# A change to a kernel

A Trainium2 kernel in raw Bass. Each change is traced through the code before it is run; then its result is given, and at the end why.

## The inputs

From the reference program:

~~~python
kernel_name = 'mk_vit_tower_d1_tok_img768_r4_e944db'
~~~

The reference program's inputs, by name, type and shape:

~~~text
x: float32 [64, 4, 96, 96]
L0_tok_ln1_g: float32 [4096]
L0_tok_ln1_b: float32 [4096]
L0_tok_W_proj: float32 [4096, 192]
L0_tok_b_proj: float32 [192]
L0_tok_ln2_g: float32 [192]
L0_tok_ln2_b: float32 [192]
L0_attn_theta: float32 [96]
L0_attn_W_combine: float32 [192, 96]
L0_ffn_router_w: float32 [8, 192]
L0_ffn_Wg: float32 [8, 768, 192]
L0_ffn_Wu: float32 [8, 768, 192]
L0_ffn_Wd: float32 [8, 192, 768]
~~~

## The kernel

This version passes the check below. Parts that the changes do not touch are left out, as marked.

~~~python
import math
from contextlib import ExitStack
import concourse.bass as bass
from concourse import mybir
def vit_tower(nc, x, ln1_g, ln1_b, w_proj, b_proj, ln2_g, ln2_b, theta, w_comb, router,
              w_exp, out, slot_x):
    f32 = mybir.dt.float32
    f16 = mybir.dt.float16
    bf16 = mybir.dt.bfloat16
    i32 = mybir.dt.int32
    u32 = mybir.dt.uint32
    ALU = mybir.AluOpType
    ACT = mybir.ActivationFunctionType
    AX = mybir.AxisListType.X
    TILES, P, KT, TOKX = x.shape
    TOK = TOKX - 1
    ONE_Q = TOK // 32 * 32
    D = w_proj.shape[1]
# ... lines 19 to 22 left out
    SPARE = 128
    NTOK = out.shape[0] - SPARE
    LAST = NTOK - (TILES - 1) * TOK
# ... lines 26 to 33 left out
    E, _, EW = w_exp.shape
# ... lines 35 to 39 left out
    CHUNK = P
    MORE = (2 * NTOK - 1) // CHUNK
    CHUNKS = E + MORE
    ROW = D + (P - D2) + 2
    NP = 8
    PW = EW // NP
    STAGES = 7
    NW = 8
    GROUPS = [(0, 2), (2, 4), (4, 5)]
    EPS = 1e-5
    BIG = 512.0
    MAGIC = 1.5 * 2.0 ** 23
    FULL_TURN = 6.283185
    TWO_PI_A = 6.28125
    TWO_PI_B = 2 * math.pi - TWO_PI_A
    RSQRT_SEED = float(0x5F1FFFF9)
    RSQRT_FIRST = 0.703952253
    RSQRT_BACK = (2.38924456, 3.0 / RSQRT_FIRST ** 2)
    RSQRT_GAIN = 0.5 * (1 + 3.2e-7) * RSQRT_FIRST ** 3
# ... lines 59 to 73 stand in the diff
        return splits_of(n, on_pool(n))
    def spread(ap, dim, n):
        shape = list(ap.shape)
        shape[dim] = n
        return ap.broadcast_to(shape)
    ctx = ExitStack()
    with ctx:
        def sb(name, shape, dt=f32):
            return ctx.enter_context(nc.sbuf_tensor(name, shape, dt))
        def sem(name):
            return ctx.enter_context(nc.semaphore(name))
        experts = sb("experts", [P, E * EW])
        flat = experts[:, :]
        hi_w = flat.bitcast(f16)
        lo_w = flat.bitcast(bf16)
        at = EARLY * EW
        gw = flat[:, at:at + KT * (D + 1)].rearrange("p (k d) -> p k d", k=KT)
        at += KT * (D + 1)
        xbuf = flat[:, at:at + 2 * KT * TOKX].rearrange("p (b k t) -> p b k t", b=2, k=KT)
        at += 2 * KT * TOKX
        GS = 4
        NG = KT // GS
        sq = flat[:, at:at + 2 * GS * TOK].rearrange("p (b k t) -> p b k t", b=2, k=GS)
        at += 2 * GS * TOK
        ssq2 = flat[:, at:at + 2 * GS * TOK].rearrange("p (b k t) -> p b k t", b=2, k=GS)
        at += 2 * GS * TOK
        def carve(size, dt=f32):
            nonlocal at
            at += size
            assert at <= E * EW
            return flat[:, at - size:at].bitcast(dt)
        diff = carve(P, i32)
        part = carve(TOK, i32)
# ... lines 107 to 113 stand in the diff
        home_i = carve(E, i32)
        away_i = carve(E, i32)
        wraw = flat[:, 2 * EW:2 * EW + KT * D].rearrange("p (k d) -> p k d", k=KT)
        stage = sb("stage", [P, STAGES, PW])
        gcol = sb("gcol", [P, KT])
        bcol = sb("bcol", [P, KT])
        ones = sb("ones", [P, P])
        share = sb("share", [P, 1])
        junk = sb("junk", [P, 8])
        ones_b = sb("ones_b", [P, P], bf16)
        ident = sb("ident", [P, P])
        ident_h = sb("ident_h", [P, P], f16)
        before = sb("before", [P, P], bf16)
        mask = sb("mask", [P, 2, TOK], f16)
        c_iota = sb("c_iota", [P, MORE, E])
        home = sb("home", [P, E])
        away = sb("away", [P, E])
        pow8 = sb("pow8", [P, MORE])
# ... lines 132 to 135 left out
        validi = sb("validi", [P, TILES], i32)
# ... lines 137 to 177 left out
        xs = sb("xs", [P, TILES, 2, ROW])
        top = sb("top", [P, TILES, 8])
        logit = sb("logit", [P, TILES, E])
        topi = sb("topi", [P, TILES, 8], u32)
# ... lines 182 to 192 left out
        base = sb("base", [P, E])
        posm = sb("posm", [P, 2, TILES, E])
        posf = sb("posf", [P, 2, TILES])
        posi = sb("posi", [P, 2, TILES], u32)
        cmp = sb("cmp", [P, MORE, E])
        cexp = sb("cexp", [P, MORE])
        word = sb("word", [P, 1])
        wordi = sb("wordi", [P, 1], i32)
        wboth = sb("wboth", [P, 3, TILES, E])
        meta = sb("meta", [P, TILES, E, 3], f16)
        slot_row = sb("slot_row", [P, E], u32)
# ... lines 204 to 210 left out
        xc = reuse_shared(4 * ROW).rearrange("p (j w) -> p j w", j=4)
        x1h = reuse_shared(2 * CHUNK, f16).rearrange("p (j k t) -> p j k t", j=2, k=2)
        x1l = reuse_shared(CHUNK, f16).rearrange("p (j t) -> p j t", j=2)
# ... lines 214 to 218 left out
        slot1 = sb("slot1", [P, CHUNK])
# ... lines 220 to 223 left out
        picks3 = late[:, TILES * PARTS:TILES * (PARTS + 3 * CHUNK)].rearrange("p (b t c) -> p b t c", b=3, t=TILES)
        picks1 = h0[:, :, :].rearrange("p t d -> p (t d)").bitcast(f16)[:, 0:TILES * CHUNK].rearrange("p (t c) -> p t c", t=TILES)
# ... lines 226 to 229 left out
        def pcol(b, off, n, rows=P):
            return ps[0:rows, b * BANK + off:b * BANK + off + n]
# ... lines 232 to 234 left out
            return 3 * BANK if t == 1 else t * 256
        def ssq_at(t):
            return (7 * BANK + 400 if t < 2 else t // 2 * BANK + 500) + t
        def in_group(g, off, n, rows):
            return ps[0:rows, g * BANK + off:g * BANK + off + n]
        LOGITS = BANK - 2 * E
        def embedded(t, off, width):
            return ps[0:TOK, emb_at(t) + off:emb_at(t) + off + width]
        SCRATCH = 468
        def scratch(g, n, off=0):
            return ps[0:TOK, g * BANK + SCRATCH + off:g * BANK + SCRATCH + off + n]
        w_in = [sem(f"w_in{j}") for j in range(NW)]
        first_in = [[sem(f"x{t}_in{j}") for j in range(NW)] for t in range(2)]
        x_in = [[sem(f"x_in{b}{q}") for q in range(XQ)] for b in range(2)]
        gain_in = sem("gain_in")
# ... lines 250 to 256 stand in the diff
        blank_out = sem("blank_out")
        pool_consts = sem("pool_consts")
        vec_consts = sem("vec_consts")
        gw_ready = sem("gw_ready")
        gw_scaled = sem("gw_scaled")
        csum_step = sem("csum_step")
        csum_ready = sem("csum_ready")
        c1_ready = sem("c1_ready")
        c_bcast = sem("c_bcast")
        sq_ready = sem("sq_ready")
        sq_used_pool = sem("sq_used_pool")
        sq_used_vec = sem("sq_used_vec")
        ssq_ready_pool = sem("ssq_ready_pool")
        ssq_done = sem("ssq_done")
        tok_step = sem("tok_step")
# ... lines 272 to 287 left out
        xs_ready = sem("xs_ready")
# ... lines 289 to 303 left out
        scattered = sem("scattered")
# ... lines 305 to 322 left out
        NSTEP = CHUNKS * STEPS
# ... lines 324 to 328 left out
        def wait_added(eng, t, j):
            if j >= 1:
                eng.wait_ge(sq_used_vec if vec_ssq(t) else sq_used_pool, (NG - 1) * (t // 2) + j)
        def squared(t, j):
            return 2 * j + t + 1 if t < 2 else NG * t + j + 1
        def term(t, j):
            return sq[:, t if t < 2 else j % 2]
        def wait_x(eng, t, j):
            if t < 2:
                eng.wait_ge(first_in[t][j], 16)
            else:
                eng.wait_ge(x_in[t % 2][j * XQ // NW], 16 * (t // 2))
        def wait_tok(eng, t, q=XQ - 1):
            eng.wait_ge(tok_step, 2 * q + t + 1 if t < 2 else XQ * t + q + 1)
        def wait_split(eng, n):
            for pool in (True, False):
# ... lines 345 to 360 stand in the diff
        @block.sync
        def _(sp):
            def load_x(t, q):
                ks = slice(q * KT // XQ, (q + 1) * KT // XQ)
                wait_tok(sp, t - 2, q)
                sp.wait_ge(sq_ready, squared(t - 2, (q + 1) * NG // XQ - 1))
                if t < 4:
                    sp.wait_ge(sq_ready, squared(1, (q + 1) * NG // XQ - 1))
                sp.dma_start(xbuf[:, t % 2, ks, :], x[t, :, ks, :]).then_inc(x_in[t % 2][q], 16)
            def load_w(j):
                ks = slice(j * KC, (j + 1) * KC)
                sp.dma_start(wraw[:, ks, :], wsrc[:, ks, :]).then_inc(w_in[j], 16)
            def load_pieces(n0, n1):
                for n in range(n0, n1):
                    e, j = divmod(n, NP)
                    k = n % STAGES
                    if n >= STAGES:
                        sp.wait_ge(split_pool if on_pool(n - STAGES) else split_vec, splits(n - STAGES))
                    sp.dma_start(stage[:, k, :], w_exp[e, :, j * PW:(j + 1) * PW]).then_inc(stage_in[k], 16)
            sp.dma_start(gcol[:, :], ln1_g).then_inc(gain_in, 16)
            sp.dma_start(bcol[:, :], ln1_b).then_inc(bias_in, 16)
            wsrc = w_proj.rearrange("(p k) d -> p k d", p=P)
            for j in range(NW):
                ks = slice(j * KC, (j + 1) * KC)
                load_w(j)
                for t in range(2):
                    sp.dma_start(xbuf[:, t, ks, :], x[t, :, ks, :]).then_inc(first_in[t][j], 16)
            for dst, src in ((theta_b, theta), (bproj_b, b_proj), (ln2g_b, ln2_g), (ln2b_b, ln2_b)):
                sp.dma_start(dst[:, :], spread(src.rearrange("(o n) -> o n", o=1), 0, P)).then_inc(consts_in, 16)
            sp.dma_start(wcomb[:, :], w_comb).then_inc(consts_in, 16)
            sp.dma_start(rt1[:, :], router[0:P, :]).then_inc(consts_in, 16)
            sp.dma_start(rt2[:, :], router[P:D, :]).then_inc(consts_in, 16)
            load_pieces(0, 2)
            load_x(2, 0)
            load_x(3, 0)
            load_pieces(2, 3)
            load_x(2, 1)
            load_x(3, 1)
            load_pieces(3, 4)
            load_x(2, 2)
            load_x(3, 2)
            load_pieces(4, 7)
            load_x(2, 3)
            load_x(3, 3)
            load_pieces(7, 9)
            load_x(4, 0)
            load_pieces(9, 11)
            load_x(4, 1)
            load_x(4, 2)
            load_pieces(11, 13)
# ... lines 411 to 418 stand in the diff
            sp.dma_start(slots[:, :, ROW - 2:ROW - 1].bitcast(i32), spare_row[:, :].rearrange("p (c o) -> p c o", o=1),
                         allow_slow_non_contiguous=True).then_inc(blank_out, 16)
            load_pieces(22, 44)
            sp.wait_ge(xn_ready, len(GROUPS))
# ... lines 423 to 440 stand in the diff
        def _(pool):
            steps = [0]
            def link(ins):
                steps[0] += 1
                ins.then_inc(pchain, 1)
                pool.wait_ge(pchain, steps[0])
            g = nc.gpsimd
            g.memset(ones[:, :], 1.0)
            g.memset(halfpi[:, :], math.pi / 2)
            g.memset(share[:, :], scaled_by(1.0) / KD)
            g.memset(blank[:, :], 0.0)
            g.memset(qv[:, :, :], 0.0)
            link(g.memset(den_sum[:, :, :], 0.0))
            for a in range(HA):
                g.memset(den_sum[:, a, a * DK:(a + 1) * DK], 1.0)
            g.memset(den_sum[:, 0, HA * DK:GROUP], 1.0)
            g.memset(cum[:, :, :], 0.0)
            for c in range(MORE):
                g.memset(pow8[:, c:c + 1], 8.0 ** c)
            link(g.iota(diff[:, :], pattern=[[-1, P]], base=0, channel_multiplier=1))
            for b in range(HB):
                r = slice(32 * b, 32 * b + 32)
                link(g.iota(part[r, :], pattern=[[0, TOK]], base=0, channel_multiplier=1))
                link(g.iota(imgd[r, :, :], pattern=[[1, IMGS], [0, SEQ]], base=0, channel_multiplier=-1))
            g.iota(e1_i[:, :], pattern=[[1, E]], base=1, channel_multiplier=0)
            g.iota(c_iota_i[:, :, :], pattern=[[1, MORE], [0, E]], base=0, channel_multiplier=0)
# ... lines 467 to 473 stand in the diff
                for j in range(j0, j1):
                    pool.wait_ge(sq_ready, squared(t, j))
                    g.tensor_tensor(acc, acc, term(t, j), ALU.add).then_inc(sq_used_pool, 1)
                    wait_added(pool, t, j)
                if j1 == NG:
                    g.tensor_tensor(acc[:, 0:2], acc[:, 0:2], acc[:, 2:4], ALU.add).then_inc(ssq_ready_pool, 1)
            def rests(n0, n1):
                for n in range(n0, n1):
                    if on_pool(n):
                        take_rest(pool, g, n)
            def low_parts(gr):
                t0, t1 = GROUPS[gr]
                pool.wait_ge(parts_high, gr + 1)
# ... lines 487 to 494 stand in the diff
            rests(1, 2)
            square_adds(0, 7, NG)
            rests(2, 3)
            square_adds(2, 1, 4)
            rests(3, 4)
            square_adds(2, 4, 5)
            rests(4, 5)
            square_adds(2, 5, NG)
            rests(5, 12)
            square_adds(4, 1, 3)
            rests(12, 14)
            g.tensor_copy(c_iota[:, :, :], c_iota_i[:, :, :])
# ... lines 507 to 536 stand in the diff
                    rows = TOK if t < TILES - 1 else LAST
                    pool.indirect_dma_start(
                        out=slot_x, out_offset=bass.IndirectOffsetOnAxis(ap=posi[0:rows, k, t:t + 1], axis=0),
# ... lines 540 to 550 stand in the diff
                    out=out, out_offset=bass.IndirectOffsetOnAxis(ap=rows, axis=0),
                    in_=yc[:, c % YB, :], in_offset=None, compute_op=ALU.add).then_inc(y_out[c % YB], 16)
            def expert_word():
                pool.wait_ge(ends_ready, 1)
                link(g.tensor_tensor(cmp[:, :, :], c_iota[:, :, :], spread(cum[:, 1:2, HALF:], 1, MORE), ALU.subtract))
                link(g.tensor_scalar(cmp[:, :, :], cmp[:, :, :], 0.0, None, ALU.is_ge))
                link(g.tensor_tensor(cmp[:, :, 0:4], cmp[:, :, 0:4], cmp[:, :, 4:8], ALU.add))
                link(g.tensor_tensor(cmp[:, :, 0:2], cmp[:, :, 0:2], cmp[:, :, 2:4], ALU.add))
                link(g.tensor_tensor(cexp[:, :], cmp[:, :, 0], cmp[:, :, 1], ALU.add))
                link(g.tensor_scalar(cexp[:, :], cexp[:, :], float(E - 1), None, ALU.min))
                link(g.tensor_tensor(cexp[:, :], cexp[:, :], pow8[:, :], ALU.mult))
                link(g.tensor_tensor(cexp[:, 0:4], cexp[:, 0:4], cexp[:, 4:8], ALU.add))
                link(g.tensor_tensor(cexp[:, 0:2], cexp[:, 0:2], cexp[:, 2:4], ALU.add))
                link(g.tensor_tensor(word[:, :], cexp[:, 0:1], cexp[:, 1:2], ALU.add))
                g.tensor_copy(wordi[:, :], word[:, :]).then_inc(word_ready, 1)
# ... lines 566 to 588 stand in the diff
            a = nc.scalar
            def squares(t, j0, j1):
                for j in range(j0, j1):
                    wait_x(sc, t, j)
                    if j == 0:
                        if t == 2:
                            sc.wait_ge(csum_ready, 1)
                        elif t > 2:
                            sc.wait_ge(ssq_done, 5 - t)
                    elif t < 2:
                        wait_added(sc, t, j - 1)
                    elif j > 2:
                        wait_added(sc, t, j - 2)
                    else:
                        wait_added(sc, j % 2 if t == 2 else t - 1, NG - 1 if t == 2 or j == 1 else NG - 2)
# ... lines 604 to 614 stand in the diff
                t0, t1 = GROUPS[gr]
                n = t1 - t0
                sc.wait_ge(angle_ready, gr + 2)
                a.activation(in_group(gr, n * Q, n * Q, TOK), in_group(gr, 0, n * Q, TOK), ACT.Sin,
                             bias=halfpi[0:TOK, 0:1], scale=-FULL_TURN).then_inc(cos_ready, 1)
            def repeat(gr, l):
                t0, t1 = GROUPS[gr]
                n = t1 - t0
                sc.wait_ge(halves_ready, 2 * gr + l + 1)
                if gr == 2 and l == 0:
                    sc.wait_ge(qT_done, 1)
                half = qhl[0:TOK, 0:n, :, l, :].rearrange("p t h d -> p (t h) d").rearrange("p h (o d) -> p h o d", o=1)
                one, two = (qab[0:TOK, side, t0 % SLOTS:t0 % SLOTS + n].rearrange("p t h r d -> p (t h) r d") for side in range(2))
                a.copy(one.rearrange("p h (o l) d -> p h o l d", o=2)[:, :, :, l, :], spread(half, 2, 2))
                last = a.copy(two[:, :, 2 * l:2 * l + 2, :], spread(half, 2, 2))
                if l:
                    last.then_inc(qab_ready, n)
            def turned(t):
                sc.wait_ge(qT_done, t + 1)
                if t:
                    sc.wait_ge(scores_done, t)
                a.copy(qabT[:, :, 0:TOK], ps_qT[:, 0:2 * HA * TP].rearrange("p (g t) -> p g t", t=TP)[:, :, 0:TOK]).then_inc(qT_ready, 1)
            def attend(t):
                sc.wait_ge(scores_done, t + 1)
                if t >= 2:
                    sc.wait_ge(pv_done, t - 1)
                elif t == 1:
                    sc.wait_ge(c_bcast, 1)
# ... lines 643 to 645 left out
            def rows(g):
                t0, t1 = GROUPS[g]
                n = t1 - t0
                sc.wait_ge(xnT_done, g + 1)
                if g:
                    sc.wait_ge(logits_done, g)
                a.copy(xnT[:, 0, 0:n, :], in_group(g, 0, n * TOK, P).rearrange("p (t c) -> p t c", t=n))
                a.copy(xnT[0:D2, 1, 0:n, :], in_group(g, 2 * TOK, n * TOK, D2).rearrange("p (t c) -> p t c", t=n)).then_inc(xnT_ready, 1)
            def parts_of(g):
                t0, t1 = GROUPS[g]
                sc.wait_ge(xn_ready, g + 1)
                a.copy(parts[0:TOK, t0:t1, 0:D], xs[0:TOK, t0:t1, 0, 0:D]).then_inc(parts_high, 1)
            def both_choices(g):
                t0, t1 = GROUPS[g]
                for k in range(2):
                    if k:
                        a.copy(xs[0:TOK, t0:t1, k, 0:D], xs[0:TOK, t0:t1, 0, 0:D])
                    last = a.copy(xs[0:TOK, t0:t1, k, D:ROW - 2], xs[0:TOK, t0:t1, 0, P:D])
                last.then_inc(xs_ready, 1)
            def table(n, func):
                a.activation(junk[:, n:n + 1], (halfpi if n else gcol)[:, 0:1], func)
            def scaled(j, h0, h1):
                sc.wait_ge(w_in[j], 16)
# ... lines 669 to 675 left out
            sc.wait_ge(gain_in, 16)
# ... lines 677 to 686 left out
            high_parts(0, 1)
            first_squares(5, 1, 6, 0)
            high_parts(1, 2)
            first_squares(6, 0, NG, 0)
            wait_tok(sc, 0)
            a.copy(c1_row, ps[ONE_Q:TOKX, emb_at(0):emb_at(0) + D]).then_inc(c1_ready, 1)
            high_parts(2, 3)
            squares(2, 0, 3)
            high_parts(3, 4)
            squares(2, 3, 5)
            high_parts(4, 6)
            squares(2, 5, 6)
            sc.wait_ge(pool_consts, 1)
            turn = ps[0:TOK, 4 * BANK:4 * BANK + Q]
            sc.wait_ge(angle_ready, 1)
            a.activation(turn, turn, ACT.Abs).then_inc(abs_done, 1)
            sc.wait_ge(abs_done, 1)
            a.activation(ctheta[0:TOK, :], turn, ACT.Sin, bias=halfpi[0:TOK, 0:1], scale=-1.0).then_inc(cos_ready, 1)
            high_parts(6, 7)
            squares(2, 6, NG)
            high_parts(7, 10)
            squares(3, 0, 1)
            high_parts(10, 11)
# ... lines 710 to 712 left out
            high_parts(11, 12)
# ... lines 714 to 719 left out
            high_parts(12, 14)
            table(1, ACT.Exp)
            squares(4, 2, 4)
            turned(0)
            high_parts(14, 15)
            squares(4, 4, 5)
            attend(0)
            squares(4, 5, 6)
            turned(1)
            high_parts(15, 16)
            table(2, ACT.Sin)
            squares(4, 6, 7)
            high_parts(16, 18)
            squares(4, 7, NG)
            cosine_of(1)
            table(3, ACT.Exp)
# ... lines 736 to 763 stand in the diff
            def silu(n):
                sc.wait_ge(gu_done, n + 1)
                if n >= 2:
                    sc.wait_ge(hid_ready, n - 1)
                a.activation(act[:, n % 2, :], pcol(n % 3, 0, BLK), ACT.Silu).then_inc(act_ready, 1)
            def hidden_high(n):
                if n < OWN:
                    sc.wait_ge(hid_ready, n + 1)
                    if n >= 2:
                        sc.wait_ge(down_step, n - 1)
                else:
                    sc.wait_ge(hidT_done, n - OWN + 1)
                a.copy(hh[:, n % 2], hid_at(n).rearrange("p (h t) -> p h t", h=HT)).then_inc(hh_ready, 1)
# ... lines 777 to 797 stand in the diff
                if n >= 1:
                    hidden_high(n - 1)
                if r == 1 and c + 1 < CHUNKS:
# ... lines 801 to 808 stand in the diff
        def _(dve):
            v = nc.vector
            steps = [0]
            def link(ins):
                steps[0] += 1
                ins.then_inc(vchain, 1)
                dve.wait_ge(vchain, steps[0])
            def rests(n0, n1):
                for n in range(n0, n1):
                    if not on_pool(n):
                        take_rest(dve, v, n)
            def begin(ins):
                steps[0] += 1
                ins.then_inc(vchain, 1)
# ... lines 823 to 831 left out
            def seed(t0, n, vv):
                return v.tensor_scalar(rs_seed[0:TOK, t0:t0 + n].bitcast(i32), vv.bitcast(i32), -0.5, RSQRT_SEED, ALU.mult, ALU.add)
# ... lines 834 to 862 left out
            def gains(j, h0=0):
                dve.wait_ge(w_in[j], 16)
                for h in range(h0, 2):
                    ks = slice(j * KC + 2 * h, j * KC + 2 * h + 2)
                    v.tensor_tensor(gw[:, ks, 0:D], wraw[:, ks, :], spread(gcol[:, ks].rearrange("p (k o) -> p k o", o=1), 2, D),
# ... lines 868 to 898 left out
            dve.wait_ge(pool_consts, 1)
# ... lines 900 to 912 left out
            v.tensor_scalar(spare_id[:, :], validi[:, 0:1], float(NTOK), None, ALU.add)
            v.tensor_scalar(row_no[:, :], validi[:, :], -float(NTOK), None, ALU.add)
            v.tensor_copy(e1[:, :], e1_i[:, :])
            link(v.tensor_scalar(valid[:, :], validi[:, :], float(NTOK), None, ALU.is_lt))
            v.tensor_scalar(slot1[:, :], diff[:, :], -1.0, own1[:, :], ALU.mult, ALU.add)
            v.tensor_scalar(pick_one, part[ONE_Q:TOKX, :], float(TOK - ONE_Q), None, ALU.is_equal)
            v.tensor_tensor(e_valid[:, :, :], spread(e1[:, :].rearrange("p (o e) -> p o e", o=1), 1, TILES),
                            spread(valid[:, :].rearrange("p (t o) -> p t o", o=1), 2, E), ALU.mult).then_inc(vec_consts, 1)
            dve.wait_ge(vec_consts, 1)
# ... lines 922 to 936 left out
            v.tensor_tensor(csum, csum, pcol(6, 0, D), ALU.add).then_inc(csum_ready, 1)
# ... lines 938 to 956 left out
            def first_norm(g):
# ... lines 958 to 960 left out
                dve.wait_ge(ssq_done, t1)
# ... lines 962 to 997 left out
            def queries(g):
# ... lines 999 to 1002 left out
                link(v.tensor_tensor(q, cosq, spread(ctheta[0:TOK, :].rearrange("p (o d) -> p o d", o=1), 1, n), ALU.mult))
                high, low = (qhl[0:TOK, 0:n, :, l, :].rearrange("p t h d -> p (t h) d") for l in range(2))
# ... lines 1005 to 1007 left out
                v.tensor_copy(high, qs).then_inc(halves_ready, 1)
                dve.wait_ge(halves_ready, 2 * g + 1)
                v.tensor_tensor(low, qs, high, ALU.subtract).then_inc(halves_ready, 1)
# ... lines 1011 to 1027 left out
            def choose(g):
# ... lines 1029 to 1042 left out
                v.tensor_tensor(first, e_valid[0:TOK, ts], spread(choice[:, :, 0:1], 2, E), ALU.is_equal)
                link(v.tensor_tensor(hot[0:TOK, 1, ts], e_valid[0:TOK, ts], spread(choice[:, :, 1:2], 2, E), ALU.is_equal))
# ... lines 1045 to 1057 left out
            values(1)
            first_norm(2)
            inverse_sums(0)
            weighed(0)
            second_norm(2)
            angles(2)
            inverse_sums(1)
            weighed(1)
            queries(2)
            values(2)
            normed(0, 2)
            inverse_sums(2)
            weighed(2)
            normed(2, 3)
            choose(0)
# ... lines 1073 to 1078 stand in the diff
                v.tensor_tensor(picks(c)[0:TOK], spread(slot1[0:TOK, :].rearrange("p (o c) -> p o c", o=1), 1, TILES),
                                spread(val_c, 2, CHUNK), ALU.is_equal).then_inc(picks_ready, 1)
            dve.wait_ge(ranks_done, 1)
            te = TILES * E
            ranks = pcol(6, 0, te).rearrange("p (t e) -> p t e", e=E)
            chosen = ps[0:TOK, 6 * BANK + te + E:6 * BANK + 2 * te + E].rearrange("p (t e) -> p t e", e=E)
            dve.wait_ge(either_ready, len(GROUPS))
            link(v.scalar_tensor_tensor(chosen, ranks[0:TOK], 1.0, either[0:TOK, 0:TILES, :], ALU.add, ALU.mult))
            pick(0, chosen[:, :, 0:1])
            v.tensor_copy(slot_val[0:TOK], chosen)
            pick(1, chosen[:, :, 1:2])
            dve.wait_ge(picks_ready, 2)
            dve.wait_ge(gexp_ready, 1)
            room = 6 * BANK + 128
            def beside(n, rows=TOK):
# ... lines 1094 to 1096 left out
                return ps[0:rows, room - n:room]
            def by_expert(w):
                return w.rearrange("p (t e) -> p t e", e=E)
            def over(w):
                return spread(w.rearrange("p (o e) -> p o e", o=1), 1, TILES)
            def along(w):
                return spread(w.rearrange("p (t o) -> p t o", o=1), 2, E)
# ... lines 1104 to 1109 left out
            v.tensor_scalar(far, near, float(CHUNK), None, ALU.is_ge)
# ... lines 1111 to 1113 left out
            link(v.tensor_scalar(fulls, counts, 1.0 / CHUNK, -1.0 / CHUNK - 0.5 + 0.5 / CHUNK, ALU.mult, ALU.add))
# ... lines 1115 to 1117 left out
            v.tensor_scalar(base[:, :], fulls, MAGIC, 0.0, ALU.subtract, ALU.max)
# ... lines 1119 to 1122 left out
            v.tensor_copy(xs[0:TOK, :, 0, ROW - 1:ROW].rearrange("p t o -> p (t o)"), share)
            v.tensor_copy(xs[0:TOK, :, 1, ROW - 1:ROW].rearrange("p t o -> p (t o)"), second)
# ... lines 1125 to 1133 left out
            link(v.tensor_tensor(fulls, ends, base[:, :], ALU.subtract))
            v.tensor_scalar(meta[0:TOK, :, :, 2], wboth[0:TOK, 0], 4096.0, None, ALU.mult).then_inc(meta_ready, 1)
            link(v.scalar_tensor_tensor(base[:, :], fulls, float(CHUNK), away[:, :], ALU.mult, ALU.add))
            link(v.tensor_tensor(far, far, over(base[0:TOK, :]), ALU.mult))
# ... lines 1138 to 1150 left out
                dst = hid_at(n) if n < OWN else hid[:, n % 2, :]
                v.tensor_tensor(dst, act[:, n % 2, :], pcol(n % 3, BLK, BLK), ALU.mult).then_inc(hid_ready, 1)
            def hidden_low(n):
                dve.wait_ge(hh_ready, n + 1)
                v.tensor_tensor(hl[:, n % 2], hid_at(n).rearrange("p (h t) -> p h t", h=HT), hh[:, n % 2],
                                ALU.subtract).then_inc(hidT_ready, 1)
            def rows_low(c):
                dve.wait_ge(xh_ready, c + 1)
                v.tensor_tensor(x1l[:, c % 2, :], pcol(7, 0, CHUNK), x1h[:, c % 2, 0, :], ALU.subtract)
                v.tensor_tensor(x1h[D2:P, c % 2, 1, :], ps[D2:P, 7 * BANK + CHUNK:7 * BANK + 2 * CHUNK], x1h[D2:P, c % 2, 1, :],
                                ALU.subtract).then_inc(xcT_ready, 1)
            def slot_facts(c):
                dve.wait_ge(xcT_done, c + 3)
                dve.wait_ge(xcT_ready, c + 3)
                facts = pcol(7, 3 * CHUNK, 3)
# ... lines 1166 to 1188 stand in the diff
            mm = nc.tensor.matmul
            tr = nc.tensor.transpose
            def embed(t, k0, k1):
                m = TOKX if t == 0 else TOK
                dst = ps[0:m, emb_at(t):emb_at(t) + D + 1]
                for k in range(k0, k1):
                    j = k // KC
                    if k % KC == 0 and (t < 2 or j % 2 == 0):
                        wait_x(pe, t, j)
                    if t == 0 and k % 2 == 0:
                        h = k % KC // 2
                        if j % 2 == 0:
                            pe.wait_ge(gw_ready, j + h + 1)
                        elif j < NW - 1 or h == 0:
                            pe.wait_ge(gw_scaled, j + h)
# ... lines 1204 to 1208 left out
            def square_sum(t):
# ... lines 1210 to 1215 left out
                last.then_inc(ssq_done, 1)
            def keep_busy(bank, n):
                for _ in range(n):
                    mm(pcol(bank, 0, BANK), ones_b[:, :], spread(ones_b[:, :].rearrange("p (o c) -> p o c", o=1), 1, BANK // P), start=True, stop=True)
# ... lines 1220 to 1229 left out
            def scores(t):
# ... lines 1231 to 1233 left out
                for b in range(HB):
                    r = slice(32 * b, 32 * b + 32)
                    dst = ps[0:TOK, (3 + b) * BANK:(3 + b) * BANK + HA * TOK]
                    mm(dst, mask[r, 0, :], spread(mask[r, 1:2, :], 1, HA), start=True, stop=False)
# ... lines 1238 to 1280 left out
            pe.wait_ge(pool_consts, 1)
            square_sum(0)
            pe.wait_ge(c1_ready, 1)
            pe.wait_ge(csum_ready, 1)
            pe.wait_ge(vec_consts, 1)
# ... lines 1286 to 1327 left out
            keep_busy(4, 1)
            route(2)
            keep_busy(4, 7)
            pe.wait_ge(either_ready, len(GROUPS))
            mm(pcol(6, 0, (TILES + 1) * E), before[:, :], either[:, :, :].rearrange("p t e -> p (t e)"), start=True, stop=False)
            for t in range(TILES):
                last = mm(pcol(6, (t + 1) * E, (TILES - t) * E), ones_b[:, :], spread(either[:, t:t + 1, :], 1, TILES - t),
                          start=False, stop=t == TILES - 1)
            last.then_inc(ranks_done, 1)
            keep_busy(5, 3)
            def seat(c):
                for t in range(TILES):
                    rows = TOK if t < TILES - 1 else LAST
                    mm(pcol(7, 3 * CHUNK, 3), picks(c)[0:rows, t, :], meta[0:rows, t, c, :], start=t == 0, stop=t == TILES - 1)
# ... lines 1342 to 1353 stand in the diff
                        for t in range(TILES):
                            rows = TOK if t < TILES - 1 else LAST
                            last = mm(pcol(7, part_n * CHUNK, CHUNK), parts[0:rows, t, part_n * P:(part_n + 1) * P], picks(c)[0:rows, t, :],
                                      start=t == 0, stop=t == TILES - 1)
# ... lines 1358 to 1364 stand in the diff
            keep_busy(5, 1)
            word_reg = pe.alloc_register("chunk_word")
            offs = [pe.alloc_register(f"expert_off{k}") for k in range(2)]
            TOP = 8 ** MORE - 1
            def offset(c):
                return c * 2 * EW if c < E else pe.snap(offs[c % 2], min_val=0, max_val=(E - 1) * 2 * EW)
            def part_w(which, off, col, n):
                w = hi_w if which == 0 else lo_w
                if isinstance(off, int):
                    at = off + which * EW + col
                    return w[:, at:at + n]
                return w[:, bass.ds(off + (which * EW + col), n)]
            def gate_up(n, off):
                c, r = divmod(n, STEPS)
# ... lines 1379 to 1381 left out
                if c < E:
                    for j in range(2 * HT):
                        dst = pcol(n % 3, j * P, CHUNK)
# ... lines 1385 to 1419 left out
            for n in range(NSTEP):
                c, r = divmod(n, STEPS)
                if r == 0:
                    if c < E:
                        wait_split(pe, NP * (c + 1) - 1)
# ... lines 1425 to 1427 left out
                    if c >= E:
                        w0 = pe.snap(word_reg, min_val=0, max_val=TOP)
                        pe.reg_mov(offs[c % 2], ((w0 >> (3 * (c - E))) & 7) * (2 * EW))
# ... lines 1431 to 1434 left out
                if r == 1 and c + 1 < CHUNKS:
# ... lines 1436 to 1438 left out
            down(NSTEP - 2, offset(CHUNKS - 1))
            turn_hidden(NSTEP - 1)
            down(NSTEP - 1, offset(CHUNKS - 1))
def kernel(x, L0_tok_ln1_g, L0_tok_ln1_b, L0_tok_W_proj, L0_tok_b_proj, L0_tok_ln2_g, L0_tok_ln2_b,
# ... lines 1443 to 1446 left out
    P, PATCH, SEQ, IMGS, TILES, BLK = 128, 32, 9, 13, 5, 256
# ... lines 1448 to 1458 left out
    E, HID, D = Wg.shape
# ... lines 1460 to 1462 left out
    w_exp = np.concatenate([gu[:, :P], np.concatenate([gu[:, P:], gu[:, P:]], axis=1), wd], axis=2)
# ... lines 1464 to 1466 left out
    ins = {
# ... lines 1468 to 1472 left out
        "router": np.asarray(L0_ffn_router_w).T, "w_exp": w_exp,
# ... lines 1474 to 1480 left out
    args.append(nc.dram_tensor("slot_x", (chunks * P, 2 * P + 2), mybir.dt.float32, kind="Internal").ap())
# ... lines 1482 to 1484 left out
~~~

## The check

Each version is built for the chip and then run in the instruction-level simulator with its race detector on. The run must end, and the outputs must be finite and agree with the reference within bounds. A version can fail by a data race, a semaphore race, a deadlock, NaN or inf, wrong values, a read of memory that it has not written, or a refusal by the build. The simulator fills memory that was never written with NaN and refuses most reads of bytes that still belong to an earlier tile.

## Change 1, to the kernel above

~~~diff
--- before.py
+++ after.py
@@ -59,15 +59,13 @@
     EARLY = 4
     YB = 4
     PB = 4
-    POOL_PIECES = 42
-    LATE_PIECES = (50,53,56,59,62,63)
-    STORED = 5
-    ACT_EXPERTS = 3
+    VEC_PIECES = (30, 37, 39, 41, 43, 45, 46, 48, 49, 51, 52, 54, 55, 57, 58, 60, 61, 63)
     XQ = 4
     def scaled_by(times):
         return 1.0 / (RSQRT_GAIN * times) ** 2
     def on_pool(n):
-        return n < POOL_PIECES or n in LATE_PIECES
+        return n not in VEC_PIECES
+    VEC_AT = VEC_PIECES[1:]
     def splits_of(n, pool):
         return sum(on_pool(i) == pool for i in range(n + 1))
     def splits(n):
@@ -107,7 +105,7 @@
         imgd = carve(TOK, i32).rearrange("p (i r) -> p i r", i=IMGS)
         mask_f = carve(3 * TOK).rearrange("p (a t) -> p a t", a=3)
         blank = carve(ROW)
-        spare_row = carve(CHUNKS - STORED, i32)
+        spare_row = carve(MORE, i32)
         theta_b = carve(Q)
         e1_i = carve(E, i32)
         c_iota_i = carve(MORE * E, i32).rearrange("p (c e) -> p c e", e=E)
@@ -250,7 +248,6 @@
         bias_in = sem("bias_in")
         consts_in = sem("consts_in")
         stage_in = [sem(f"stage_in{j}") for j in range(STAGES)]
-        high_in = [sem(f"high_in{j}") for j in range(ACT_EXPERTS, E)]
         hi_done = sem("hi_done")
         split_vec = sem("split_vec")
         split_pool = sem("split_pool")
@@ -345,16 +342,12 @@
                 if count := splits_of(n, pool):
                     eng.wait_ge(split_pool if pool else split_vec, count)
         def wait_rows(eng, c):
-            d = c - STORED
+            d = c - E
             eng.wait_ge(xc_in[d % 4], 16 * (d // 4 + 1))
         def take_rest(eng, ops, n):
             e, j = divmod(n, NP)
             to = 2 * e * EW + j * PW
-            if e < ACT_EXPERTS:
-                eng.wait_ge(hi_done, n + 1)
-            else:
-                eng.wait_ge(high_in[e - ACT_EXPERTS], 16)
-                eng.wait_ge(stage_in[n % STAGES], 16 * (n // STAGES + 1))
+            eng.wait_ge(hi_done, n + 1)
             ops.tensor_tensor(lo_w[:, to + EW:to + EW + PW], stage[:, n % STAGES, :], hi_w[:, to:to + PW],
                               ALU.subtract).then_inc(split_pool if on_pool(n) else split_vec, 1)
         block = ctx.enter_context(nc.Block())
@@ -411,8 +404,8 @@
             load_x(4, 3)
             load_pieces(13, 15)
             sp.wait_ge(pool_consts, 1)
-            slots = slot_x.rearrange("(c p) w -> p c w", p=CHUNK)[:, STORED:CHUNKS, :]
-            sp.dma_start(slots[:, :, 0:ROW], spread(blank[:, :].rearrange("p (o w) -> p o w", o=1), 1, CHUNKS - STORED)).then_inc(blank_out, 16)
+            slots = slot_x.rearrange("(c p) w -> p c w", p=CHUNK)[:, E:CHUNKS, :]
+            sp.dma_start(slots[:, :, 0:ROW], spread(blank[:, :].rearrange("p (o w) -> p o w", o=1), 1, MORE)).then_inc(blank_out, 16)
             sp.dma_start(out[NTOK:NTOK + SPARE, :], blank[0:SPARE, 0:D]).then_inc(blank_out, 16)
             load_pieces(15, 22)
             sp.wait_ge(blank_out, 32)
@@ -423,18 +416,13 @@
             for a, n, rows in ((0, TILES - 1, TOK), (TILES - 1, 1, LAST)):
                 sp.dma_start(out[a * TOK:a * TOK + n * rows, :].rearrange("(t p) d -> p t d", p=rows),
                              h1[0:rows, a:a + n, :]).then_inc(out_base, 16)
-            load_pieces(44, 57)
-            def load_rows(c):
-                d = c - STORED
+            load_pieces(44, NP * E)
+            sp.wait_ge(scattered, 16 * 2 * TILES)
+            for c in range(E, CHUNKS):
+                d = c - E
                 if d >= 4:
                     sp.wait_ge(y_out[(c - 4) % YB], 16 * ((c - 4) // YB + 1))
                 sp.dma_start(xc[:, d % 4, :], slot_x[c * CHUNK:(c + 1) * CHUNK, :]).then_inc(xc_in[d % 4], 16)
-            sp.wait_ge(scattered, 16 * 2 * TILES)
-            for c in range(STORED, STORED + 4):
-                load_rows(c)
-            load_pieces(57, NP * E)
-            for c in range(STORED + 4, CHUNKS):
-                load_rows(c)
             for j in range(YB):
                 sp.wait_ge(y_out[j], 16 * (CHUNKS // YB))
         @block.gpsimd
@@ -467,7 +455,7 @@
             g.iota(home_i[:, :], pattern=[[CHUNK, E]], base=0, channel_multiplier=0)
             g.iota(away_i[:, :], pattern=[[-CHUNK, E]], base=(E - 1) * CHUNK, channel_multiplier=0)
             g.iota(validi[:, :], pattern=[[TOK, TILES]], base=0, channel_multiplier=1)
-            g.iota(spare_row[:, :], pattern=[[0, CHUNKS - STORED]], base=NTOK, channel_multiplier=1).then_inc(pool_consts, 1)
+            g.iota(spare_row[:, :], pattern=[[0, MORE]], base=NTOK, channel_multiplier=1).then_inc(pool_consts, 1)
             pool.wait_ge(pool_consts, 1)
             def square_adds(t, j0, j1):
                 acc = ssq(t)
@@ -487,8 +475,6 @@
                 g.tensor_tensor(parts[0:TOK, t0:t1, D:P + P], xs[0:TOK, t0:t1, 0, P:D], parts[0:TOK, t0:t1, P:D], ALU.subtract)
                 g.tensor_tensor(parts[0:TOK, t0:t1, P + P:], xs[0:TOK, t0:t1, 0, 0:P], parts[0:TOK, t0:t1, 0:P],
                                 ALU.subtract).then_inc(parts_ready, 1)
-            def high_by_dma(e):
-                pool.dma_start(hi_w[:, 2 * e * EW:2 * e * EW + EW], w_exp[e, :, :]).then_inc(high_in[e - ACT_EXPERTS], 16)
             square_adds(0, 1, 6)
             rests(0, 1)
             square_adds(0, 6, 7)
@@ -507,30 +493,20 @@
             g.tensor_copy(home[:, :], home_i[:, :])
             link(g.tensor_copy(away[:, :], away_i[:, :]))
             square_adds(4, 3, 4)
-            pool.wait_ge(csum_ready, 1)
-            for e in range(ACT_EXPERTS, EARLY):
-                high_by_dma(e)
             rests(14, 15)
             square_adds(4, 4, 6)
             rests(15, 16)
             square_adds(4, 6, NG)
-            rests(16, 17)
-            wait_tok(pool, TILES - 1)
-            pool.wait_ge(ssq_done, TILES)
-            pool.wait_ge(blank_out, 48)
-            pool.wait_ge(vec_consts, 1)
-            for e in range(EARLY, E):
-                high_by_dma(e)
-            rests(17, 24)
+            rests(16, 24)
             for t in range(TILES):
                 for k in range(2):
                     g.iota(xs[:, t, k, ROW - 2:ROW - 1].bitcast(i32), pattern=[[0, 1]], base=t * TOK, channel_multiplier=1)
             rests(24, 30)
             low_parts(0)
             low_parts(1)
-            rests(30, 31)
+            rests(30, 32)
             low_parts(2)
-            rests(31, POOL_PIECES)
+            rests(32, 45)
             def scatter_rows(n0, n1):
                 for n in range(n0, n1):
                     t, k = divmod(n, 2)
@@ -540,11 +516,11 @@
                         in_=xs[0:rows, t, k, :], in_offset=None).then_inc(scattered, 16)
             def add_out(c):
                 pool.wait_ge(y_ready, c + 1)
-                if c < STORED:
+                if c < E:
                     rows = slot_row[:, c:c + 1]
                 else:
                     wait_rows(pool, c)
-                    rows = xc[:, (c - STORED) % 4, ROW - 2:ROW - 1].bitcast(u32)
+                    rows = xc[:, (c - E) % 4, ROW - 2:ROW - 1].bitcast(u32)
                 if c:
                     pool.wait_ge(y_out[(c - 1) % YB], 16 * ((c - 1) // YB + 1))
                 pool.indirect_dma_start(
@@ -566,23 +542,27 @@
             pool.wait_ge(blank_out, 48)
             pool.wait_ge(slots_ready, 1)
             pool.wait_ge(xs_ready, 1)
-            scatter_rows(0, 4)
-            pool.wait_ge(xs_ready, 2)
-            scatter_rows(4, 8)
+            scatter_rows(0, 2)
+            rests(45, 48)
+            scatter_rows(2, 4)
             pool.wait_ge(out_base, 32)
             add_out(0)
+            rests(48, 51)
+            pool.wait_ge(xs_ready, 2)
+            scatter_rows(4, 6)
+            rests(51, 54)
+            add_out(1)
+            scatter_rows(6, 7)
+            rests(54, 57)
+            scatter_rows(7, 8)
+            add_out(2)
+            rests(57, 60)
             pool.wait_ge(xs_ready, len(GROUPS))
             scatter_rows(8, 10)
-            add_out(1)
-            rests(LATE_PIECES[0], LATE_PIECES[1])
-            add_out(2)
-            rests(LATE_PIECES[1], LATE_PIECES[3])
             add_out(3)
-            rests(LATE_PIECES[3], LATE_PIECES[5])
-            add_out(4)
-            rests(LATE_PIECES[5], NP * E)
+            rests(60, NP * E)
             expert_word()
-            for c in range(5, CHUNKS):
+            for c in range(4, CHUNKS):
                 add_out(c)
         @block.scalar
         def _(sc):
@@ -604,11 +584,16 @@
                     dst = ssq(t) if j == 0 else term(t, j)
                     a.activation(dst, xbuf[:, t % 2, j * GS:(j + 1) * GS, 0:TOK], ACT.Square).then_inc(sq_ready, 1)
             def high_parts(n0, n1):
-                for n in range(n0, min(n1, ACT_EXPERTS * NP)):
+                for n in range(n0, n1):
                     e, j = divmod(n, NP)
                     to = 2 * e * EW + j * PW
                     if n == NP * 2:
                         sc.wait_ge(csum_ready, 1)
+                    if n == NP * EARLY:
+                        wait_tok(sc, TILES - 1)
+                        sc.wait_ge(ssq_done, TILES)
+                        sc.wait_ge(blank_out, 48)
+                        sc.wait_ge(vec_consts, 1)
                     sc.wait_ge(stage_in[n % STAGES], 16 * (n // STAGES + 1))
                     a.copy(hi_w[:, to:to + PW], stage[:, n % STAGES, :]).then_inc(hi_done, 1)
             def cosine_of(gr):
@@ -736,28 +721,36 @@
             attend(1)
             repeat(1, 0)
             repeat(1, 1)
-            high_parts(18, 21)
+            high_parts(18, 19)
             turned(2)
             attend(2)
             turned(3)
-            high_parts(21, 22)
+            high_parts(19, 20)
             attend(3)
             table(4, ACT.Sin)
-            high_parts(22, 23)
+            high_parts(20, 21)
             cosine_of(2)
             table(5, ACT.Exp)
             repeat(2, 0)
             repeat(2, 1)
-            high_parts(23, 24)
+            high_parts(21, 22)
             turned(4)
+            high_parts(22, 23)
             attend(4)
+            high_parts(23, 25)
             parts_of(0)
+            high_parts(25, 26)
             parts_of(1)
+            high_parts(26, 27)
             rows(0)
+            high_parts(27, 28)
             rows(1)
+            high_parts(28, 29)
             rows(2)
             parts_of(2)
+            high_parts(29, 32)
             both_choices(0)
+            high_parts(32, 34)
             sc.wait_ge(gap_ready, 1)
             a.activation(gexp[0:TOK, :], gap[0:TOK, :], ACT.Exp).then_inc(gexp_ready, 1)
             table(6, ACT.Silu)
@@ -777,21 +770,23 @@
             def rows_high(c):
                 sc.wait_ge(xcT_done, c + 1)
                 a.copy(x1h[:, c % 2], pcol(7, 0, 2 * CHUNK).rearrange("p (k t) -> p k t", k=2)).then_inc(xh_ready, 1)
-                if c < STORED:
+                if c < E:
                     a.copy(x1l[:, c % 2, :], pcol(7, 2 * CHUNK, CHUNK)).then_inc(xcT_ready, 1)
             def finish(c):
                 sc.wait_ge(down_step, (c + 1) * STEPS)
-                if c < STORED:
+                if c < E:
                     sc.wait_ge(meta_read, c + 1)
                     w = slot_w[:, 0, c:c + 1]
                 else:
                     wait_rows(sc, c)
-                    w = xc[:, (c - STORED) % 4, ROW - 1:ROW]
+                    w = xc[:, (c - E) % 4, ROW - 1:ROW]
                 if c >= YB:
                     sc.wait_ge(y_out[c % YB], 16 * (c // YB))
                 a.activation(yc[:, c % YB, :], pcol(Y_BANKS[c % 2], 0, D), ACT.Copy, scale=w).then_inc(y_ready, 1)
+            high_parts(34, 37)
             rows_high(0)
-            both_choices(1)
+            high_parts(37, 39)
+            high = 39
             for n in range(NSTEP):
                 c, r = divmod(n, STEPS)
                 silu(n)
@@ -801,8 +796,12 @@
                     rows_high(c + 1)
                 if r == 2 and c:
                     finish(c - 1)
-                if n == 2:
-                    both_choices(2)
+                for _ in range(1 if n == 0 or n >= 4 and r == 1 else 2):
+                    if high < NP * E:
+                        high_parts(high, high + 1)
+                        high += 1
+                if n in (1, 3):
+                    both_choices(n // 2 + 1)
             hidden_high(NSTEP - 1)
             finish(CHUNKS - 1)
         @block.vector
@@ -1073,6 +1072,7 @@
             choose(1)
             choose(2)
             v.tensor_tensor(gap[0:TOK, :], top[0:TOK, :, 1], top[0:TOK, :, 0], ALU.subtract).then_inc(gap_ready, 1)
+            rests(30, 31)
             def pick(c, val_c):
                 if c >= PB:
                     dve.wait_ge(xcT_done, c - PB + 3)
@@ -1166,23 +1166,19 @@
                 v.tensor_scalar(slot_row[:, c:c + 1], facts[:, 0:1], spare_id[:, 0:1], None, ALU.add)
                 link(v.tensor_copy(slot_w[:, 1, c:c + 1], facts[:, 1:2]))
                 v.scalar_tensor_tensor(slot_w[:, 0, c:c + 1], facts[:, 2:3], 1.0 / 4096, slot_w[:, 1, c:c + 1], ALU.mult, ALU.add).then_inc(meta_read, 1)
-            mine = [n for n in range(NP * E) if not on_pool(n)]
-            rests(mine[0], mine[1] + 1)
-            done = 2
             for n in range(NSTEP):
                 c, r = divmod(n, STEPS)
                 gate(n)
                 if n >= 1:
                     hidden_low(n - 1)
-                if r == 1 and STORED <= c + 1 < CHUNKS:
+                if r == 1 and E <= c + 1 < CHUNKS:
                     rows_low(c + 1)
-                if r == 1 and c + 2 < STORED:
+                if r == 1 and c + 2 < E:
                     pick(c + 2, slot_val[0:TOK, :, c + 2:c + 3])
-                if r == 2 and 1 <= c <= STORED:
+                if r == 2 and 1 <= c <= E:
                     slot_facts(c - 1)
-                if done < len(mine):
-                    take_rest(dve, v, mine[done])
-                    done += 1
+                if n < len(VEC_AT):
+                    rests(VEC_AT[n], VEC_AT[n] + 1)
             hidden_low(NSTEP - 1)
         @block.tensor
         def _(pe):
@@ -1342,12 +1338,12 @@
             def turn_rows(c):
                 if c:
                     pe.wait_ge(xcT_ready, c)
-                if 3 <= c <= STORED + 2:
+                if 3 <= c <= E + 2:
                     pe.wait_ge(meta_read, c - 2)
-                if 0 <= c - 2 < STORED:
+                if 0 <= c - 2 < E:
                     pe.wait_ge(meta_ready, 1)
                     seat(c - 2)
-                if c < STORED:
+                if c < E:
                     pe.wait_ge(picks_ready, c + 1)
                     pe.wait_ge(parts_ready, len(GROUPS))
                     for part_n in range(3):
@@ -1358,7 +1354,7 @@
                     last.then_inc(xcT_done, 1)
                 else:
                     wait_rows(pe, c)
-                    d = c - STORED
+                    d = c - E
                     tr(pcol(7, 0, CHUNK), xc[:, d % 4, 0:P], ident[:, :])
                     tr(pcol(7, CHUNK, CHUNK), xc[:, d % 4, P:P + CHUNK], ident[:, :]).then_inc(xcT_done, 1)
             turn_rows(0)
~~~

### Trace

1. Hunks in order.
 - Constants: STORED, ACT_EXPERTS, POOL_PIECES and LATE_PIECES go; VEC_PIECES (18 entries) and VEC_AT (17) arrive.
 - `spare_row` is carved with MORE columns.
 - `high_in` goes; `wait_rows` uses d = c - E; `take_rest` waits only on `hi_done`.
 - SP: blanks chunks E and up; loads pieces 44..63, then waits on `scattered`, then loads rows.
 - Pool: `high_by_dma` and its waits go; the rests are re-cut; scatters, rests and add_outs interleave.
 - ACT: `high_parts` covers all 64 pieces, with four waits at n = 32; new calls before and inside the loop.
 - DVE: `rests(30, 31)` after `gap_ready`; `rests(VEC_AT[n])` per step; picks, facts and rows_low switch at E.
 - PE: `turn_rows` switches at E.

2. Sizes. `cmp[:, :, 4:8]` and `cexp[:, 4:8]` give E = 8 and MORE = 8, so CHUNKS = 16 and there are 64 pieces. TOK is 13*9 = 117. The line defining STEPS is left out; `r == 2` needs at least 3, and 3 is used below.

3. Is each piece's low part made once, in order? Pool ranges run 0-1-2-3-4-5-12-14-15-16-24-30-32-45-48-51-54-57-60-64 without a gap, skipping VEC_PIECES. DVE takes 30, then 37, 39, 41, 43, 45, 46, 48, 49, 51, 52, 54, 55, 57, 58, 60, 61, 63 at n = 0..16. Both ascend, so `splits(n)` matches each single-engine counter. ACT's changed ranges run 18-19-20-21-22-23-25-26-27-28-29-32-34-37-39, then singles. `hi_done` has one in-order incrementer, so `hi_done >= n + 1` means piece n.

4. The removed waits. `high_by_dma` had `csum_ready` for expert 3, and tok, `ssq_done`, `blank_out` 48 and `vec_consts` for 4..7. ACT has `csum_ready` at n = 16 and the other four at n = 32. Pool's own reads of the overlaid `c_iota_i`, `home_i` and `away_i` lie under the low part of piece 63, now written by DVE after `hi_done` 64; what orders them against DVE's write now? ACT's piece 32, copied before that `hi_done` value, waits on `stage_in[4]`, whose load waits `split_pool >= splits(25)`. Piece 25 is in `rests(24, 30)`, issued by Pool after those copies; the Pool queue is strict FIFO, and each Q7 core keeps its own partitions on these ops. The increment comes when that later instruction completes on all cores, so the chain holds. `blank` and `spare_row` are released by `blank_out` 48.

5. Stage reuse: load n waits for the split of n-7, and that split waited for the high copy. Both readers are finished.

6. Deadlock before the loop. ACT reaches piece 31 with its load needing split 24, thus hi 25: done by `high_parts(23, 25)`. Pool's `rests(24, 30)` needs hi 30, given by ACT's `high_parts(29, 32)`, which follows `parts_of(2)` and needs `xn_ready` 3, no Pool low part. `low_parts(2)` follows `rests(30, 32)`, needing hi 32: same ACT call. DVE piece 30 needs hi 31 and stands after `gap_ready`; ACT waits on `gap_ready` only after piece 33, whose load needs split 26. ACT pieces 34..36 need splits 27..29. ACT then waits in `rows_high(0)` for PE, which needs `parts_ready` 3 and pick 0; DVE passes piece 30 before the pick. Pieces 37, 38 need splits 30 (DVE) and 31 (Pool). No cycle.

7. ACT in the loop: n0: 39; n1: 40,41; n2: 42,43; n3: 44,45; n4: 46; n5: 47,48; n6: 49,50; n7: 51; n8: 52,53; n9: 54,55; n10: 56; n11: 57,58; n12: 59,60; n13: 61; n14: 62,63. Could DVE wait for a later ACT step? DVE n=0 takes 37 (ready), n=1 takes 39 (ACT n0), n=4 takes 45 (n3), n=8 takes 51 (n7), n=12 takes 57 (n11), n=16 takes 63 (n14): always earlier steps. The reverse: ACT n3 piece 44 needs split 37 (DVE n0); n4 piece 46 needs 39 (DVE n1); n8 piece 53 needs 46 (DVE n5); n14 piece 62 needs 55 (DVE n11). Also earlier.

8. Pool in the loop. `rests(32, 45)` needs hi 45, ACT n3; up to there ACT needs Pool splits no higher than 38. `rests(45, 48)` needs hi 48 at n5. `add_out(0)` waits for `finish(0)` at ACT n5, which wants `meta_read` 1 from DVE n5; DVE's `gate(5)` and `hidden_low(4)` need only silu(5) and hidden_high(4), both ahead of finish there. Then piece 50 needs n6, 53 n8, `add_out(1)` n8, 56 n10, `add_out(2)` n11, 59 n12, `add_out(3)` and 62 n14. ACT's calls on them: piece 57 needs 50, piece 60 needs 53, piece 63 needs 56 (after `add_out(1)`). Each lies behind already reached steps. PE's `wait_split` 63 at n = 21 follows all of these.

9. Scatter readiness: n = 0..3 are t = 0,1 (group 0, `xs_ready` 1); 4..7 are t = 2,3 (`xs_ready` 2, ACT n1); 8,9 are t = 4 (`xs_ready` 3, ACT n3). Each wait stands in front. `blank_out` 48 still precedes the scatters. SP waits for 160 on `scattered`, all ten DMAs complete, before reading rows.

10. Row buffers: d = 0..7 on four slots. Chunk 12 waits `y_out[0]` >= 48, chunks 0, 4, 8, so slot 0's user 8 is finished. The wait value 16*(d//4+1) fits. Final waits are 64 each, four add_outs per slot.

11. Picks 5, 6, 7 are new. `pick(c)` for c >= 4 waits `xcT_done` c-1: pick(7) at DVE n16 needs 6, from turn_rows(5) at PE n13, which holds seat(3), last reader of that slot. `slot_row` has E columns, `meta` has E; the copy `v.tensor_copy(slot_val[0:TOK], chosen)` fills all eight values. The `picks` selector and shape of `slot_w` are left out.

12. Bank 7. turn_rows(8) and (9) seat 6 and 7, then transpose; (10) waits `meta_read` 8. slot_facts(7) at DVE n26 waits `xcT_done` 10 and `xcT_ready` 10, after rows_low(9) at n25, so the bank is quiet. Does `xcT_ready` race when its incrementer changes from ACT to DVE? rows_low(8) waits `xh_ready` 9, after ACT's increment for chunk 7. Ordered. rows_low starts at c+1 = 8, matching ACT's `c < E`.

13. Values: home chunks 5..7 now use the one-hot product already used for 0..4; slot_x rows below chunk 8 are scattered but never read.

14. Forecast: the removed waits return on ACT, and the pipelines interlock without a cycle. The riskiest new access is ACT's high copy of piece 32 over the overlaid `gw`, closed by the four waits at `NP * EARLY`. A pass is expected, with residual risk in the hidden overlays of `late` and `h0`.

Verdict before the run: it passes the check (chance of passing: 85 in 100).

### Result

The version passed the check.

## Why change 1 passed

A near version deadlocked:

~~~text
DeadlockException: Deadlock detected!
simulate(): machine quiescent with 42 timeline(s) still parked — deadlock:
  core 0 I-1012: parked on SemWait { wait: SyncWait { sync_type: semaphore, id: 202, ant_name: Some("hid_ready"), wait_mode: sem_ge_imm, wait_value: Some(4), wait_reg: None }, receive_overhead_ns: 4 }
  core 0 I-1995: parked on SemWait { wait: SyncWait { sync_type: semaphore, id: 142, ant_name: Some("hi_done"), wait_mode: sem_ge_imm, wait_value: Some(47), wait_reg: None }, receive_overhead_ns: 7 }
[cut]
~~~

From that version to this one:

~~~diff
--- before.py
+++ after.py
@@ -60,5 +60,5 @@
     YB = 4
     PB = 4
-    VEC_PIECES = (30, 41, 43, 46, 48, 50, 52, 53, 55, 57, 58, 60, 61, 62)
+    VEC_PIECES = (30, 37, 39, 41, 43, 45, 46, 48, 49, 51, 52, 54, 55, 57, 58, 60, 61, 63)
     XQ = 4
     def scaled_by(times):
@@ -507,5 +507,5 @@
             rests(30, 32)
             low_parts(2)
-            rests(32, 46)
+            rests(32, 45)
             def scatter_rows(n0, n1):
                 for n in range(n0, n1):
@@ -543,26 +543,23 @@
             pool.wait_ge(slots_ready, 1)
             pool.wait_ge(xs_ready, 1)
-            scatter_rows(0, 1)
-            rests(46, 48)
-            scatter_rows(1, 2)
-            rests(48, 50)
+            scatter_rows(0, 2)
+            rests(45, 48)
             scatter_rows(2, 4)
             pool.wait_ge(out_base, 32)
             add_out(0)
-            rests(50, 52)
+            rests(48, 51)
             pool.wait_ge(xs_ready, 2)
-            scatter_rows(4, 5)
-            rests(52, 55)
-            scatter_rows(5, 6)
+            scatter_rows(4, 6)
+            rests(51, 54)
             add_out(1)
-            rests(55, 57)
             scatter_rows(6, 7)
+            rests(54, 57)
+            scatter_rows(7, 8)
+            add_out(2)
             rests(57, 60)
-            add_out(2)
-            scatter_rows(7, 8)
+            pool.wait_ge(xs_ready, len(GROUPS))
+            scatter_rows(8, 10)
+            add_out(3)
             rests(60, NP * E)
-            pool.wait_ge(xs_ready, len(GROUPS))
-            add_out(3)
-            scatter_rows(8, 10)
             expert_word()
             for c in range(4, CHUNKS):
@@ -789,6 +786,6 @@
             high_parts(34, 37)
             rows_high(0)
-            high_parts(37, 38)
-            high = 38
+            high_parts(37, 39)
+            high = 39
             for n in range(NSTEP):
                 c, r = divmod(n, STEPS)
@@ -800,5 +797,5 @@
                 if r == 2 and c:
                     finish(c - 1)
-                for _ in range(1 if n >= 4 and r == 1 else 2):
+                for _ in range(1 if n == 0 or n >= 4 and r == 1 else 2):
                     if high < NP * E:
                         high_parts(high, high + 1)
~~~

The tightest place is the DVE/ACT loop. `gate(n + 1)` stands behind `rests(VEC_AT[n], VEC_AT[n] + 1)`, and ACT's step n+2 reaches `hidden_high(n + 1)`, which waits for that gate. The high copy of DVE's piece at step n must therefore be made by the end of ACT step n+1 at the latest, and by the end of ACT step n where step n+1 has `r == 2` and c from 1 to E, since `finish(c - 1)` then waits for `meta_read` behind that same piece. This rule comes from the code's in-order streams.

In the near version `VEC_AT[2]` is 46, so DVE at n = 2 waits `hi_done` >= 47, the message's I-1995. ACT has pieces 0..37 before the loop and two per step: 38..45 by the end of n = 3, so `hi_done` is 46. At n = 4 it runs `hidden_high(3)`, waiting `hid_ready` >= 4 (likely I-1012) before copying piece 46. `gate(3)` would give that value but stands behind DVE's piece 46: a cycle.

This version's ACT quota also ends n = 3 at piece 45 (39 pieces before the loop, then 1+2+2+2). What protects it is `VEC_PIECES = (30, 37, 39, 41, 43, 45, 46, ...`: DVE takes 41 at n = 2, copied at ACT n = 1, and reaches 46 at n = 5, copied at n = 4. Every later entry, up to 63 at n = 16 (ACT n = 14), was also copied at an earlier step.

On a chip. No chip run of this version is shown, and a pass in the simulator leaves that open.

The trace in hindsight. The forecast was right. Step 7 decided it: it listed the pieces of every ACT step and set six of the 17 DVE loop pieces (step 3 lists them all) beside the step that copies them, the relation the near version breaks. It did not write out n = 2, where the near version stops. Step 2 used three steps per chunk because the line defining `STEPS` is left out; steps 7, 8, 11 and 12 rest on that, but the n = 2 against n = 4 comparison of the near version does not. Step 11 left the `picks` selector and the shape of `slot_w` open, and step 14 the overlays of `late` and `h0`; the pass settles these for the simulator only. Step 14 named the copy of piece 32 as riskiest; the near run instead points to the loop schedule that step 7 had closed.

To carry over. When work pieces are redistributed between in-order engines that also feed each other in a loop, tabulate for each consumer step the piece it waits for, and check that the producer issues that piece before its own first wait on anything behind that consumer step.
